# A change to a kernel

A Trainium2 kernel in Tile. Each change is traced through the code before it is run; then its result is given, and at the end why.

## The inputs

From the reference program:

~~~python
kernel_name = 'mk_conv_attn_hybrid_d2_conv_nhwc128_b553b7'
def setup_inputs(seed: int = 0):
    np.random.seed(seed)
    _w = jnp.asarray
    def _rec_inputs():
        import jax
        import jax.numpy as jnp
        _gk = jax.random.key(seed)
        x = 7.22e-05 + 1 * jax.random.normal(jax.random.fold_in(_gk, 1), (16, 64, 64, 128), jnp.float32)
        return x
    x = _rec_inputs()
    def _L0_conv_setup():
        import jax, jax.numpy as jnp
        import numpy as np
        from jax import lax
        B, H, W_DIM, C = (16, 64, 64, 128)
        KH, KW = (3, 3)
        key = jax.random.key(seed)
        k1, k2 = jax.random.split(key)
        x = jax.random.normal(k1, (B, H, W_DIM, C), dtype=jnp.float32)
        W = jax.random.normal(k2, (KH, KW, C, 2 * C), dtype=jnp.float32) * 0.05
        b = jnp.zeros((2 * C,), dtype=jnp.float32)
        return {'x': x, 'W': W, 'b': b}
    _L0_conv_all = _L0_conv_setup()
    _L0_conv_in = {k: v for k, v in _L0_conv_all.items() if k in ('W', 'b', )}
    del _L0_conv_all
    def _L1_attn_setup():
        import jax, jax.numpy as jnp
        import numpy as np
        DIM = 128
        NUM_HEADS = 8
        key = jax.random.key(seed)
        ks = jax.random.split(key, 5)
        B, L, C = (4, 16384, DIM)
        x = jax.random.normal(ks[0], (B, L, C), dtype=jnp.float32)
        w_qkv = jax.random.normal(ks[1], (C, 3 * C), dtype=jnp.float32) * C ** (-0.5)
        b_qkv = jax.random.normal(ks[2], (3 * C,), dtype=jnp.float32) * 0.02
        w_proj = jax.random.normal(ks[3], (C, C), dtype=jnp.float32) * C ** (-0.5)
        b_proj = jax.random.normal(ks[4], (C,), dtype=jnp.float32) * 0.02
        return {'x': x, 'w_qkv': w_qkv, 'b_qkv': b_qkv, 'w_proj': w_proj, 'b_proj': b_proj}
    _L1_attn_all = _L1_attn_setup()
    _L1_attn_in = {k: v for k, v in _L1_attn_all.items() if k in ('w_qkv', 'b_qkv', 'w_proj', 'b_proj', )}
    del _L1_attn_all
    def _L1_ffn_setup():
        import jax, jax.numpy as jnp
        import numpy as np
        B, S, D, E, H, O, K = (512, 2048, 128, 64, 512, 128, 8)
        key = jax.random.key(seed)
        k0, k1, k2, k3 = jax.random.split(key, 4)
        x = jax.random.normal(k0, (B, S, D), dtype=jnp.float32)
        gate_w = jax.random.normal(k1, (E, D), dtype=jnp.float32) * (1.0 / np.sqrt(D))
        gate_b = jnp.zeros((E,), dtype=jnp.float32)
        weight1 = jax.random.uniform(k2, (E, D + 1, H), dtype=jnp.float32, minval=-1.0, maxval=1.0) * (1.0 / np.sqrt(D + 1))
        weight2 = jax.random.uniform(k3, (E, H + 1, O), dtype=jnp.float32, minval=-1.0, maxval=1.0) * (1.0 / np.sqrt(H + 1))
        return {'x': x, 'gate_w': gate_w, 'gate_b': gate_b, 'weight1': weight1, 'weight2': weight2}
    _L1_ffn_all = _L1_ffn_setup()
    _L1_ffn_in = {k: v for k, v in _L1_ffn_all.items() if k in ('gate_w', 'gate_b', 'weight1', 'weight2', )}
    del _L1_ffn_all
    return {
        "x": x,
        "L0_conv_W": _L0_conv_in["W"],
        "L0_conv_b": _L0_conv_in["b"],
        "L1_attn_w_qkv": _L1_attn_in["w_qkv"],
        "L1_attn_b_qkv": _L1_attn_in["b_qkv"],
        "L1_attn_w_proj": _L1_attn_in["w_proj"],
        "L1_attn_b_proj": _L1_attn_in["b_proj"],
        "L1_ffn_gate_w": _L1_ffn_in["gate_w"],
        "L1_ffn_gate_b": _L1_ffn_in["gate_b"],
        "L1_ffn_weight1": _L1_ffn_in["weight1"],
        "L1_ffn_weight2": _L1_ffn_in["weight2"],
    }
~~~

## The kernel

This version passes the check below. Parts that the changes do not touch are left out, as marked.

~~~python
from contextlib import ExitStack
import concourse.bass as bass
import concourse.tile as tile
from concourse import mybir
from concourse.bass import ds
from concourse.masks import make_identity
from concourse._compat import with_exitstack
F32 = mybir.dt.float32
BF16 = mybir.dt.bfloat16
I32 = mybir.dt.int32
AF = mybir.ActivationFunctionType
ALU = mybir.AluOpType
AX = mybir.AxisListType
PSUM = bass.MemoryType.PSUM
DRAM = bass.MemoryType.DRAM
P = 128
B, IMG, C = 16, 64, 128
NPIX = IMG * IMG
NCH = 8
SW = IMG // NCH
CHW = NPIX // NCH
NA = CHW // P
HEADS, HD = 8, 16
E, FF = 64, 512
NH = NA * HEADS
STEPS = 32
# ... lines 27 to 32 stand in the diff
PREP_AT = [150, 154, 158, 162, 168, 182, 186, 190]
HUGE = -3.0e38
def bcast(ap, axis, n):
    shape = list(ap.shape)
    return ap.unsqueeze(axis).to_broadcast(shape[:axis] + [n] + shape[axis:])
def at_image(ap, b):
    return ap[b : b + 1] if isinstance(b, int) else ap[ds(b, 1)]
def window(k):
    return min(max(SW * k - int(REACH), 0), IMG - WIN)
@with_exitstack
def conv_attn_moe_kernel(
    ctx: ExitStack,
    tc: tile.TileContext,
    x: bass.AP,
# ... lines 47 to 57 left out
):
    nc = tc.nc
    dram = ctx.enter_context(tc.tile_pool(name="dram", bufs=1, space=DRAM))
    t2_d = dram.tile([B, NPIX, C], F32, name="t2_d")
    wt_d = dram.tile([B, E, NPIX], F32, name="wt_d")
    oe_d = dram.tile([B, E, C], F32, name="oe_d")
    const = ctx.enter_context(tc.tile_pool(name="const", bufs=1))
# ... lines 65 to 67 left out
    with ExitStack() as s:
        Images(s, tc, x, conv_w, conv_b, w_qkv, b_qkv, w_proj, b_proj, gate_w, gate_b,
               dram, t2_d, wt_d, pooled).run()
# ... lines 71 to 74 left out
class Plan:
    def __init__(self):
        self.slots = {}
    def add(self, slot, fn):
        self.slots.setdefault(slot, []).append(fn)
    def emit(self, slot):
        for fn in self.slots.get(slot, ()):
            fn()
    def emit_all(self):
        for slot in sorted(self.slots):
            self.emit(slot)
    def take(self, other, lo, hi, shift):
        for slot in sorted(other.slots):
            if lo <= slot < hi:
                for fn in other.slots[slot]:
                    self.add(slot + shift, fn)
class Images:
    def __init__(self, ctx, tc, x, conv_w, conv_b, w_qkv, b_qkv, w_proj, b_proj, gate_w, gate_b,
                 dram, t2_d, wt_d, pooled):
        self.tc, self.nc, self.x = tc, tc.nc, x
        self.t2_d, self.wt_d, self.pooled = t2_d, wt_d, pooled
# ... lines 96 to 104 stand in the diff
        self.ps_c = ctx.enter_context(tc.tile_pool(name="ps_c", bufs=1, space=PSUM))
        ps_a = ctx.enter_context(tc.tile_pool(name="ps_a", bufs=1, space=PSUM))
        self.acc = ps_a.tile([P, CHW], F32, name="acc")
        def keep(shape, name, dtype=F32):
            return cp.tile(shape, dtype, name=name)
        self.ident = ident = keep([P, P], "ident")
        make_identity(nc, ident)
        self.big = keep([P, NPIX], "big")
        self.wconv = wconv = keep([P, 9, 2, C], "wconv")
        wraw = self.big[:, : 9 * 2 * C].rearrange("p (t o) -> p t o", t=9)
        nc.sync.dma_start(wraw, conv_w.rearrange("kh kw c o -> c (kh kw) o"))
        for s in range(2):
            nc.vector.tensor_copy(wconv[:, :, s, :], wraw[:, :, s::2])
        self.cb = keep([P, 2], "cb")
        nc.sync.dma_start(self.cb, conv_b.rearrange("(c s) -> c s", s=2))
        self.wqkv = keep([P, 3 * C], "wqkv")
        nc.sync.dma_start(self.wqkv, w_qkv)
        self.bqkv = keep([P, 3, C], "bqkv")
        nc.sync.dma_start(self.bqkv, b_qkv.rearrange("(s c) -> s c", s=3).partition_broadcast(P))
        self.wproj = keep([P, C], "wproj")
        nc.sync.dma_start(self.wproj, w_proj)
        self.bproj = keep([P, C], "bproj")
        nc.sync.dma_start(self.bproj, b_proj.partition_broadcast(P))
        graw = keep([E, C], "graw")
# ... lines 129 to 132 left out
        gps = self.bank("gps")[:, 0, :E]
        nc.tensor.transpose(gps, graw, ident[:E, :E])
        nc.vector.tensor_copy(self.gate, gps)
        self.half = keep([P, NA], "half")
        nc.vector.memset(self.half, -0.5)
        self.one = keep([P, 1], "one")
        nc.vector.memset(self.one, 1.0)
        grp = keep([P, 32], "grp")
        nc.vector.tensor_reduce(grp, ident.rearrange("p (g k) -> p g k", k=4), AX.X, ALU.add)
        self.avg = keep([P, P], "avg")
        nc.vector.tensor_scalar(
            self.avg.rearrange("p (g k) -> p g k", k=4), bcast(grp, 2, 4), 0.25, None, ALU.mult
        )
# ... lines 146 to 174 stand in the diff
        nc.gpsimd.memset(pad[:, IMG + 1, :], 0.0)
        nc.gpsimd.memset(pad[:, 1 : IMG + 1, 0], 0.0)
        nc.gpsimd.memset(pad[:, 1 : IMG + 1, IMG + 1], 0.0)
        self.cd = keep([P, 2, CHW], "cd")
        self.pc = keep([P, 3, 2, CHW], "pc", BF16)
        self.farthest = keep([P, 2], "farthest")
        nc.vector.memset(self.farthest, 0.0)
        self.xl = keep([P, NA, C], "xl")
        self.gst = keep([P, NCH, nc.vector.BN_STATS_DIM], "gst")
        self.gmv = keep([P, 4], "gmv")
        self.xres = [keep([P, NA, C], f"xres{i}") for i in range(2)]
        self.t1 = [keep([P, NA, C], f"t1{i}") for i in range(2)]
        self.tr = [keep([P, CHW], f"tr{i}") for i in range(2)]
# ... lines 188 to 193 stand in the diff
        self.den = keep([P, NH, HD], "den")
        self.att = keep([P, NH, HD], "att")
        self.sc = [keep([P, 4, HD, HD], f"sc{i}") for i in range(2)]
        self.ev = keep([P, 4, HD, HD], "ev")
        self.logits = keep([E, NPIX], "logits")
        self.top8 = keep([E, 8], "top8")
        self.ntop = keep([E, 1], "ntop")
        self.ssum = keep([E, NCH], "ssum")
        self.rsum = keep([E, 1], "rsum")
        self.pool_sum = keep([P, E], "pool_sum")
    def bank(self, name):
        return self.bcp.tile([P, 2, 512], F32, name=name, tag="bc")
    def prep(self, b, turns, slot, norm_slot):
        nc, plan, st = self.nc, Plan(), {}
        xt = at_image(self.x, b).rearrange("b r w c -> (b r w) c").rearrange(
            "(t a p) c -> t p a c", a=NA, p=P)
        def load(t):
            nc.sync.dma_start(self.xl, xt[t])
        def turn(t):
            st["ps"] = self.bank("xps")
            for a in range(NA):
                nc.tensor.transpose(st["ps"][:, 0, P * a : P * (a + 1)], self.xl[:, a, :], self.ident)
        def stats(t):
            v = self.big[:, CHW * t : CHW * (t + 1)]
            nc.scalar.copy(v, st["ps"][:, 0, :])
            nc.vector.bn_stats(self.gst[:, t, :], v)
        for t, at in enumerate(turns):
            plan.add(at - 3, lambda t=t: load(t))
            plan.add(at + 0.5, lambda t=t: turn(t))
            plan.add(at + 1, lambda t=t: stats(t))
# ... lines 224 to 226 left out
        def group2():
            st["ps"] = self.bank("gps")[:, 0, :]
            nc.tensor.matmul(st["ps"][:, 0:2], self.avg, gmv[:, 0:2], start=True, stop=True)
        def group3():
            nc.vector.tensor_copy(gmv[:, 2:4], st["ps"][:, 0:2])
            nc.vector.tensor_tensor(gmv[:, 0:1], gmv[:, 0:1], gmv[:, 2:3], ALU.subtract)
            nc.vector.tensor_tensor(gmv[:, 1:2], gmv[:, 0:1], gmv[:, 0:1], ALU.mult)
        def group4():
            st["ps"] = self.bank("gps")[:, 0, :]
            nc.tensor.matmul(st["ps"][:, 0:1], self.avg, gmv[:, 1:2], start=True, stop=True)
        def group5():
            nc.vector.scalar_tensor_tensor(
                gmv[:, 3:4], st["ps"][:, 0:1], GN_EPS, gmv[:, 3:4], ALU.add, ALU.add
            )
            nc.gpsimd.tensor_tensor(gmv[:, 3:4], gmv[:, 3:4], self.half[:, 0:1], ALU.pow)
        for i, fn in enumerate((group1, group2, group3, group4, group5)):
            plan.add(slot + i + 0.5 * (i % 2), fn)
        def normalize(t):
            nc.vector.tensor_scalar(
                self.pad[:, 1 + 8 * t : 9 + 8 * t, 1 : 1 + IMG],
# ... lines 247 to 267 stand in the diff
            if t == 0:
                st["ps"] = self.ps_c.tile([P, CHW], F32, name="cps", tag="c")
            kh, kw = divmod(t, 3)
            nc.tensor.matmul(
                st["ps"], self.wconv[:, t, s, :],
                self.pad[:, kh + par : kh + par + 63 : 2, kw + 16 * col : kw + 16 * col + 16],
                start=(t == 0), stop=(t == 8),
            )
        def coords(s):
            ps, hs = st["ps"], slice(256 * s, 256 * (s + 1))
            off = ps.rearrange("p (r w t) -> p t r w", w=SW, t=2)
            cd = self.cd[:, :, hs].rearrange("p t (r w) -> p t r w", w=SW)
            cb = self.cb[:, s : s + 1]
            nc.vector.scalar_tensor_tensor(
                cd[:, 0], off[:, 0], cb, bcast(self.iot[:, 32 * s : 32 * (s + 1)], 2, SW),
                ALU.add, ALU.add,
            )
            nc.vector.scalar_tensor_tensor(
                cd[:, 1], off[:, 1], cb, bcast(self.iot[:, SW * k : SW * (k + 1)], 1, 32),
                ALU.add, ALU.add,
            )
            far = self.sm.tile([P, 1], F32, name="far")
            nc.vector.tensor_reduce(far, ps, AX.X, ALU.max, apply_absolute_value=True)
            nc.vector.tensor_tensor(
                self.farthest[:, s : s + 1], self.farthest[:, s : s + 1], far, ALU.max
# ... lines 293 to 302 stand in the diff
            nc.scalar.copy(self.pc[:, 1], self.cd)
# ... lines 304 to 314 stand in the diff
                plan.add(slot + 10 * s + t + 0.5, lambda s=s, t=t: tap(s, t))
            plan.add(slot + 10 * s + 9, lambda s=s: coords(s))
# ... lines 317 to 378 stand in the diff
        def stats():
            for a in range(NA):
                st = self.sm.tile([P, nc.vector.BN_STATS_DIM], F32, name="ln_st")
                nc.vector.bn_stats(st, src[:, a, :])
# ... lines 383 to 396 stand in the diff
            v = at_image(ap, b)
            if len(v.shape) == 4:
                v = v.rearrange("b r w c -> b (r w) c")
            return v.rearrange("b (r q h a) c -> (b q) r h (a c)", r=IMG, q=NCH, h=2)[k]
        def copy(ap, t, load):
            for h in range(2):
                at, rows = strip(ap)[:, h], t.rearrange("(r h) a c -> r h (a c)", h=2)[:, h]
                nc.sync.dma_start(*((rows, at) if load else (at, rows)))
        def add(rel, fn):
            plan.add(slot + rel, fn)
        xres, t1 = self.xres[k % 2], self.t1[k % 2]
        add(-6, lambda: copy(self.x, xres, True))
        add(0, lambda: nc.scalar.copy(self.tr[0], self.acc))
        def first():
            st["ps"] = self.bank("mps")
            for a in range(NA):
                nc.tensor.transpose(
                    st["ps"][:, 0, P * a : P * (a + 1)], self.tr[0][:, a::NA], self.ident
                )
        add(1.5, first)
# ... lines 417 to 419 left out
        self.layer_norm(t1, self.xln, plan, slot + 2)
        def turn(src, name):
            st["ps"] = self.bank(name)
            for a in range(NA):
                nc.tensor.transpose(st["ps"][:, 0, P * a : P * (a + 1)], src[:, a, :], self.ident)
        xlnT = self.tr[1].rearrange("d (a p) -> d a p", a=NA)
        add(4.5, lambda: turn(self.xln, "lps"))
        add(5, lambda: nc.scalar.copy(self.tr[1], st["ps"][:, 0, :]))
        def qkv_mm(i):
            st["q", i] = self.bank("qps")
            for a in range(2):
                nc.tensor.matmul(st["q", i][:, a, : 3 * C], xlnT[:, 2 * i + a, :], self.wqkv,
                                 start=True, stop=True)
        def qkv_add(i):
            nc.vector.tensor_tensor(
                self.qkv[:, :, 2 * i : 2 * i + 2, :].rearrange("p s a c -> p a s c"),
                st["q", i][:, :, : 3 * C].rearrange("p a (s c) -> p a s c", s=3),
                bcast(self.bqkv, 1, 2), ALU.add,
# ... lines 438 to 445 left out
        def ends():
            nc.scalar.mul(qa, qa, C ** -0.5)
            nc.vector.tensor_reduce(self.kmm[:, 0, :], ka, AX.X, ALU.max)
            nc.vector.tensor_reduce(self.kmm[:, 1, :], ka, AX.X, ALU.min)
        def scores():
            nc.gpsimd.tensor_tensor(top, qa, bcast(self.kmm[:, 0, :], 2, HD), ALU.mult)
            nc.gpsimd.tensor_tensor(den, qa, bcast(self.kmm[:, 1, :], 2, HD), ALU.mult)
# ... lines 453 to 455 left out
        add(12, lambda: nc.gpsimd.tensor_tensor(t1, t1, bcast(self.bproj, 1, NA), ALU.add))
        def score(i):
            hs, sc = slice(4 * i, 4 * (i + 1)), self.sc[i % 2]
            nc.gpsimd.tensor_tensor(sc, bcast(qa[:, hs], 3, HD), bcast(ka[:, hs], 2, HD), ALU.mult)
            nc.gpsimd.tensor_tensor(sc, sc, bcast(top[:, hs], 3, HD), ALU.subtract)
        def weigh(i):
            hs = slice(4 * i, 4 * (i + 1))
            nc.gpsimd.tensor_tensor(self.ev, self.sc[i % 2], bcast(va[:, hs], 2, HD), ALU.mult)
        ng = NH // 4
        begin = [13 + (21 * i) // 8 for i in range(ng + 1)]
        for i in range(ng + 1):
# ... lines 467 to 477 left out
            if i % 4 == 3:
                hs = slice(4 * (i - 3), 4 * (i + 1))
                add(begin[i] + 4, lambda hs=hs: nc.vector.reciprocal(den[:, hs], den[:, hs]))
        rel = begin[ng] + 3
        add(rel, lambda: nc.vector.tensor_tensor(att, att, den, ALU.mult))
        atf = att.rearrange("p (a h) d -> p a (h d)", a=NA)
        attT = self.tr[0].rearrange("d (a p) -> d a p", a=NA)
        add(rel + 2.5, lambda: turn(atf, "ops"))
        add(rel + 3, lambda: nc.scalar.copy(self.tr[0], st["ps"][:, 0, :]))
        def proj():
            st["ps"] = self.bank("pps")
            for a in range(NA):
                nc.tensor.matmul(st["ps"][:, 0, P * a : P * (a + 1)], attT[:, a, :], self.wproj,
                                 start=True, stop=True)
        def second():
            v = t1.rearrange("p a c -> p (a c)")
            nc.vector.tensor_tensor(v, st["ps"][:, 0, :], v, ALU.add)
            copy(self.t2_d, t1, False)
        add(rel + 4.5, proj)
        add(rel + 5, second)
        self.layer_norm(t1, self.xln, plan, slot + rel + 6)
# ... lines 499 to 502 left out
        xinT = self.tr[1].rearrange("d (p a) -> d p a", a=NA)
        add(rel + 9, lambda: nc.scalar.copy(
            xinT, st["ps"][:, 0, :].rearrange("d (a p) -> d p a", a=NA)))
        def gate():
            st["ps"] = self.bank("gps")
            nc.tensor.matmul(st["ps"][:E, 0, :], self.gate, self.tr[1], start=True, stop=True)
        add(rel + 10.5, gate)
        add(rel + 11, lambda: nc.scalar.activation(
            self.logits[:, CHW * k : CHW * (k + 1)], st["ps"][:E, 0, :], AF.Identity,
            bias=self.gb))
        return plan
    def tail(self, b, slot, turns):
        nc, plan, st = self.nc, Plan(), {}
        logits, mark = self.logits, self.big[:E]
        def best():
            nc.vector.max(self.top8, logits)
            nc.vector.tensor_scalar(self.ntop, self.top8[:, 0:1], -1.0, None, ALU.mult)
        def expo(k):
            ks = slice(CHW * k, CHW * (k + 1))
            nc.scalar.activation(
                logits[:, ks], logits[:, ks], AF.Exp, bias=self.ntop,
                accum_out=self.ssum[:, k : k + 1],
            )
        def choose(k):
            ks = slice(CHW * k, CHW * (k + 1))
            nc.vector.scalar_tensor_tensor(
                mark[:, ks], mark[:, ks], HUGE, logits[:, ks], ALU.is_le, ALU.mult
# ... lines 530 to 533 left out
        def scale(k):
            ks = slice(CHW * k, CHW * (k + 1))
            nc.vector.tensor_scalar(mark[:, ks], mark[:, ks], self.rsum, None, ALU.mult)
        plan.add(slot, best)
        plan.add(slot + 2, lambda: nc.vector.match_replace(mark, self.top8, logits, HUGE))
        for k in range(NCH):
            plan.add(slot + 4 + k, lambda k=k: expo(k))
            plan.add(slot + 5 + k, lambda k=k: choose(k))
            plan.add(slot + 14 + k, lambda k=k: scale(k))
        plan.add(slot + 13, total)
        plan.add(slot + 22, lambda: nc.sync.dma_start(
            at_image(self.wt_d, b).rearrange("b e n -> (b e) n"), mark))
        def load(k):
            nc.sync.dma_start(
                self.xl.rearrange("p a c -> p (a c)"),
                at_image(self.xin_d, b).rearrange("b n p f -> (b n) p f")[k])
        def turn(k):
            st["ps"] = self.bank("wps")
            for a in range(NA):
                nc.tensor.transpose(
                    st["ps"][:, 0, E * a : E * (a + 1)],
                    mark[:, CHW * k + a : CHW * (k + 1) : NA], self.ident[:E, :E],
                )
        def copy(k):
            st["wt"] = self.sm.tile([P, NA * E], F32, name="wtT", bufs=1)
            nc.scalar.copy(st["wt"], st["ps"][:, 0, : NA * E])
        def add(k):
            st["ps"] = self.bank("pacc")
            for a in range(NA):
                nc.tensor.matmul(
                    st["ps"][:, 0, :E], self.xl[:, a, :], st["wt"][:, E * a : E * (a + 1)],
                    start=(a == 0), stop=(a == NA - 1),
                )
        def keep(k):
            if k == 0:
                nc.vector.tensor_copy(self.pool_sum, st["ps"][:, 0, :E])
            else:
                nc.vector.tensor_tensor(self.pool_sum, st["ps"][:, 0, :E], self.pool_sum, ALU.add)
            if k == NCH - 1:
                nc.vector.tensor_copy(
                    self.pooled[:, :, b : b + 1] if isinstance(b, int)
                    else self.pooled[:, :, ds(b, 1)], self.pool_sum.unsqueeze(2))
        for k in range(NCH):
            for at, fn in ((-2, load), (0.5, turn), (1, copy), (2.5, add), (3, keep)):
                plan.add(turns[k] + at, lambda fn=fn, k=k: fn(k))
        return plan
    def image(self, b, before, following):
        plan = Plan()
        if before:
            for k in (6, 7):
                plan.take(self.tokens(b - 1, k, STEPS * (k + 1) + 5), SLOTS, 2 * SLOTS, -SLOTS)
            plan.take(self.tail(b - 1, 54, TAIL_AT), 0, SLOTS, 0)
# ... lines 586 to 599 stand in the diff
        with tc.manual_schedule():
            self.prep(0, range(3, 67, 8), 80, 90).emit_all()
            for t in range(8):
                self.load_rows(t)
            self.conv(0, 0).emit_all()
            self.image(0, False, True)
        with tc.For_i(1, B - 1, 1) as b:
            with tc.manual_schedule():
                self.image(b, True, True)
        with tc.manual_schedule():
            self.image(B - 1, True, False)
            last = Plan()
            for k in (6, 7):
                last.take(self.tokens(B - 1, k, STEPS * (k + 1) + 5), SLOTS, 2 * SLOTS, -SLOTS)
            last.take(self.tail(B - 1, 54, TAIL_AT), 0, SLOTS, 0)
            last.emit_all()
        self.general()
    def general(self):
        tc, nc = self.tc, self.nc
        far, cb = self.farthest, self.cb
        bias = self.sm.tile([P, 2], F32, name="bias")
        nc.vector.tensor_reduce(
            bias, cb.unsqueeze(2), AX.X, ALU.max, apply_absolute_value=True)
        nc.vector.tensor_tensor(far, far, bias, ALU.add)
        worst = self.sm.tile([P, 1], F32, name="worst")
        nc.vector.tensor_reduce(worst, far, AX.X, ALU.max)
        ps = self.bank("fps")[0:1, 0, :P]
        nc.tensor.transpose(ps, worst, self.ident)
        most = self.sm.tile([1, 1], F32, name="most")
        nc.vector.tensor_reduce(most, ps, AX.X, ALU.max)
        nc.vector.tensor_scalar(most, most, REACH, None, ALU.is_gt)
        flag = self.sm.tile([1, 1], I32, name="flag")
        nc.vector.tensor_copy(flag, most)
        over = nc.values_load(flag[0:1, 0:1], min_val=0, max_val=1)
        with tc.If(over > 0):
            red2 = self.ev.rearrange("p a b c -> p (a b c)")
            with tc.For_i(0, B, 1) as b:
                with tc.manual_schedule():
                    self.prep(b, range(3, 67, 8), 80, 90).emit_all()
                    for t in range(8):
                        self.load_rows(t)
# ... lines 641 to 684 stand in the diff
    hp = ctx.enter_context(tc.tile_pool(name="exph", bufs=2))
    pp = ctx.enter_context(tc.tile_pool(name="expp", bufs=2, space=PSUM))
    nf = FF // P
    for e0 in range(0, E, EG):
        es = slice(e0, e0 + EG)
        w1 = wp.tile([P, EG, FF], F32, name="w1")
        nc.sync.dma_start(w1, weight1[es, 0:C, :].rearrange("e d f -> d e f"))
        b1 = wp.tile([1, EG, FF], F32, name="b1")
        nc.sync.dma_start(b1, weight1[es, C : C + 1, :].rearrange("e d f -> d e f"))
        w2 = wp.tile([P, EG, nf, C], F32, name="w2")
        for e in range(EG):
            nc.scalar.dma_start(
                w2[:, e], weight2[e0 + e, 0:FF, :].rearrange("(n f) o -> f n o", f=P)
            )
        b2 = wp.tile([1, EG, C], F32, name="b2")
        nc.scalar.dma_start(b2, weight2[es, FF : FF + 1, :].rearrange("e f o -> f e o"))
        hps = pp.tile([P, EG, nf, B], F32, name="hps")
        for e in range(EG):
            for n in range(nf):
                fs = slice(P * n, P * (n + 1))
# ... lines 705 to 708 left out
        h = hp.tile([P, EG, nf, B], F32, name="h")
        nc.scalar.activation(h, hps, AF.Gelu)
        yps = pp.tile([B, EG, C], F32, name="yps")
        for e in range(EG):
            for n in range(nf):
                nc.tensor.matmul(yps[:, e, :], h[:, e, n, :], w2[:, e, n, :],
                                 start=(n == 0), stop=False)
            nc.tensor.matmul(yps[:, e, :], ones[0:1, :], b2[:, e, :], start=False, stop=True)
        y = hp.tile([B, EG, C], F32, name="y")
        nc.vector.tensor_copy(y, yps)
        nc.sync.dma_start(oe_d[:, es, :], y)
def combine(ctx, tc, t2_d, wt_d, oe_d, out):
    nc = tc.nc
    lp = ctx.enter_context(tc.tile_pool(name="cmb", bufs=3))
    pp = ctx.enter_context(tc.tile_pool(name="cmbp", bufs=4, space=PSUM))
    def strips(image):
        return image.rearrange("(r q h a) c -> r h q (a c)", r=IMG, q=NCH, h=2)
    for b in range(B):
        wt = lp.tile([E, NPIX], F32, name="wt")
        nc.scalar.dma_start(wt, wt_d[b])
        oe = lp.tile([E, C], F32, name="oe")
        nc.scalar.dma_start(oe, oe_d[b])
        t2 = lp.tile([P, NCH, NA, C], F32, name="t2c")
        rows = t2.rearrange("(r h) q a c -> r h q (a c)", h=2)
        for h in range(2):
            nc.sync.dma_start(rows[:, h], strips(t2_d[b])[:, h])
        for k in range(NCH):
            ops = pp.tile([P, NA, C], F32, name="cops")
            for a in range(NA):
                nc.tensor.matmul(ops[:, a, :], wt[:, CHW * k + a : CHW * (k + 1) : NA], oe,
                                 start=True, stop=True)
            nc.vector.tensor_tensor(t2[:, k], t2[:, k], ops, ALU.add)
        for h in range(2):
            nc.sync.dma_start(strips(out[b].rearrange("r w c -> (r w) c"))[:, h], rows[:, h])
_INS = ['x', 'L0_conv_W', 'L0_conv_b', 'L1_attn_w_qkv', 'L1_attn_b_qkv', 'L1_attn_w_proj',
        'L1_attn_b_proj', 'L1_ffn_gate_w', 'L1_ffn_gate_b', 'L1_ffn_weight1', 'L1_ffn_weight2']
_OUTS = [((B, IMG, IMG, C), 'float32')]
def kernel(**inputs):
# ... lines 747 to 753 left out
    for name in _INS:
        a = _np.ascontiguousarray(inputs[name])
        arrays[f"in_{name}_dram"] = a
        args.append(nc.dram_tensor(f"in_{name}_dram", a.shape, _mybir.dt.from_np(a.dtype), kind="ExternalInput").ap())
    for i, (shape, dtype) in enumerate(_OUTS):
        dt = _mybir.dt.from_np(_np.dtype(dtype))
        args.append(nc.dram_tensor(f"out_{i}_dram", shape, dt, kind="ExternalOutput").ap())
# ... lines 761 to 765 left out
~~~

## The check

Each version is built for the chip and then run in the instruction-level simulator with its race detector on. The run must end, and the outputs must be finite and agree with the reference within bounds. A version can fail by a data race, a semaphore race, a deadlock, NaN or inf, wrong values, a read of memory that it has not written, or a refusal by the build. The simulator fills memory that was never written with NaN and refuses most reads of bytes that still belong to an earlier tile. Tile gives a tile its slot at its first write; tiles of one tag take their slots in the order in which the code first writes them, while other ready work may be reordered; a deadlock over slots is found when the kernel is built.

## Change 1, to the kernel above

~~~diff
--- before.py
+++ after.py
@@ -27,6 +27,8 @@
 SLOTS = NCH * STEPS
 WIN = 32
 REACH = 12.0
+NSEG = (IMG // 2 + int(REACH)) * SW
+SEG0 = CHW - NSEG
 GN_EPS, LN_EPS = 1e-5, 1e-5
 EG = 4
 TAIL_AT = [86, 91, 96, 101, 115, 120, 125, 131]
@@ -96,9 +98,10 @@
         nc = tc.nc
         self.xn_d = dram.tile([C, IMG, IMG], F32, name="xn_d")
         self.xin_d = dram.tile([B, NCH, P, NA * C], F32, name="xin_d")
+        self.pc_d = dram.tile([C, 3, 2, CHW], BF16, name="pc_d")
         self.cp = cp = ctx.enter_context(tc.tile_pool(name="imgc", bufs=1))
-        self.hat = ctx.enter_context(tc.tile_pool(name="hat", bufs=3))
-        self.prp = ctx.enter_context(tc.tile_pool(name="prp", bufs=5))
+        self.hat = ctx.enter_context(tc.tile_pool(name="hat", bufs=1))
+        self.prp = ctx.enter_context(tc.tile_pool(name="prp", bufs=6))
         self.sm = ctx.enter_context(tc.tile_pool(name="sm", bufs=2))
         self.bcp = ctx.enter_context(tc.tile_pool(name="bcp", bufs=2, space=PSUM))
         self.ps_y = ctx.enter_context(tc.tile_pool(name="ps_y", bufs=2, space=PSUM))
@@ -146,29 +149,46 @@
         self.iot = keep([P, IMG], "iot")
         nc.gpsimd.iota(self.iot, [[1, IMG]], base=0, channel_multiplier=0,
                        allow_small_or_imprecise_dtypes=True)
-        self.sel = keep([97, 32, IMG], "sel", BF16)
-        self.selw = keep([97, 32, WIN], "selw", BF16)
-        for t in range(3):
-            ps = slice(32 * t, 32 * (t + 1))
-            nc.vector.tensor_copy(self.sel[ps], bcast(ident[ps, ps], 2, IMG))
-            for a in range(2):
-                chs = slice(32 * t + 16 * a, 32 * t + 16 * (a + 1))
-                nc.vector.tensor_copy(
-                    self.selw[ps].rearrange("p (t a h) n -> p t a h n", a=2, h=2)[:, :, a],
-                    bcast(ident[ps, chs].rearrange("p (t h) -> p t h", h=2), 3, WIN),
+        sgn = keep([P, IMG], "sgn", BF16)
+        nc.vector.memset(sgn[:, : IMG // 2], -1.0)
+        nc.vector.memset(sgn[:, IMG // 2 :], 1.0)
+        srow = keep([1, IMG], "srow")
+        nc.vector.tensor_scalar(
+            srow[:, : IMG // 2], self.iot[0:1, : IMG // 2], 1.0, None, ALU.add)
+        nc.vector.tensor_scalar(
+            srow[:, IMG // 2 :], self.iot[0:1, IMG // 2 :], -1.0, 1.0, ALU.mult, ALU.add)
+        srow16 = keep([1, IMG], "srow16", BF16)
+        nc.vector.tensor_copy(srow16, srow)
+        id16 = keep([16, 16], "id16", BF16)
+        nc.vector.tensor_copy(id16, ident[:16, :16])
+        ones16 = keep([1, 16], "ones16", BF16)
+        nc.vector.memset(ones16, 1.0)
+        pat = keep([P, 16], "pat", BF16)
+        nc.vector.memset(pat, 0.0)
+        for a in range(2):
+            for t in range(3):
+                nc.sync.dma_start(pat[64 * a + 16 * t : 64 * a + 16 * (t + 1)], id16)
+            nc.sync.dma_start(pat[64 * a + 48 : 64 * a + 49], ones16)
+            nc.sync.dma_start(sgn[64 * a + 48 : 64 * a + 49], srow16)
+        self.pat, self.sgn = pat, sgn
+        self.sel = keep([P, 8, 2, 2, 32], "sel", BF16)
+        for s in range(2):
+            for h in range(2):
+                nc.vector.tensor_tensor(
+                    self.sel[:, :, s, h], bcast(pat[:, h::2], 2, 32),
+                    bcast(sgn[:, 32 * s : 32 * (s + 1)], 1, 8), ALU.mult,
                 )
-        for sel, n in ((self.sel, IMG), (self.selw, WIN)):
-            nc.vector.tensor_scalar(
-                sel[96:97], bcast(self.iot[96:97, :n], 1, 32), -1.0, None, ALU.mult
-            )
-        self.parts = [keep([97, 4, 2, CHW], f"parts{i}", BF16) for i in range(2)]
+        self.selw = [keep([P, 8, 2 * WIN], f"selw{i}", BF16) for i in range(2)]
+        self.parts = [keep([P, 4, 2, CHW], f"parts{i}", BF16) for i in range(2)]
         for t in self.parts:
-            nc.vector.memset(t[96:97], 1.0)
-        self.red = keep([P, 8, 32], "red")
-        nc.vector.memset(self.red, 0.0)
-        rflat = self.red.rearrange("p t m -> p (t m)")
-        for u in range(4):
-            nc.vector.memset(rflat[32 * u : 32 * (u + 1), 16 * (u // 2) + u % 2 :: 34], -1.0)
+            nc.vector.memset(t, 1.0)
+        self.red = [keep([P, 8, 32], f"red{o}") for o in range(2)]
+        for o in range(2):
+            nc.vector.memset(self.red[o], 0.0)
+            rflat = self.red[o].rearrange("p t m -> p (t m)")
+            for u in range(4):
+                nc.vector.memset(
+                    rflat[32 * u : 32 * (u + 1), 16 * (u // 2 ^ o) + u % 2 :: 34], 1.0)
         self.xr = [keep([P, 8, IMG], f"xr{t}") for t in range(8)]
         self.pad = pad = keep([P, IMG + 2, IMG + 2], "pad")
         nc.gpsimd.memset(pad[:, 0, :], 0.0)
@@ -188,6 +208,7 @@
         self.xln = keep([P, NA, C], "xln")
         self.mv = keep([P, NA, 2], "mv")
         self.rstd = keep([P, NA], "rstd")
+        self.shift = keep([P, NA], "shift")
         self.qkv = keep([P, 3, NA, C], "qkv")
         self.kmm = keep([P, 2, NH], "kmm")
         self.top = keep([P, NH, HD], "top")
@@ -247,21 +268,46 @@
                 self.big[:, CHW * t : CHW * (t + 1)].rearrange("p (i j) -> p i j", j=IMG),
                 gmv[:, 2:3], gmv[:, 3:4], ALU.subtract, ALU.mult,
             )
-        def store(t):
-            rs = slice(32 * t, 32 * (t + 1))
-            nc.sync.dma_start(
-                self.xn_d[:, rs, :], self.pad[:, 1 + 32 * t : 33 + 32 * t, 1 : 1 + IMG]
-            )
+        pin = self.pad[:, 1 : 1 + IMG, 1 : 1 + IMG]
+        big = self.big.rearrange("p (i j) -> p i j", j=IMG)
+        mid = IMG // 2
+        def along(s):
+            if s == 0:
+                nc.vector.tensor_tensor(
+                    big[:, :, : mid - 1], pin[:, :, : mid - 1], pin[:, :, 1:mid], ALU.subtract)
+                nc.scalar.copy(big[:, :, mid - 1 : mid + 1], pin[:, :, mid - 1 : mid + 1])
+            else:
+                nc.vector.tensor_tensor(
+                    big[:, :, mid + 1 :], pin[:, :, mid + 1 :], pin[:, :, mid : IMG - 1],
+                    ALU.subtract)
+        def down(r):
+            st = self.xl.rearrange("p a c -> p (a c)").rearrange("p (i j) -> p i j", j=IMG)
+            lo, hi = 8 * r, 8 * (r + 1)
+            if r == 3:
+                nc.vector.tensor_tensor(
+                    st[:, :7], big[:, lo : hi - 1], big[:, lo + 1 : hi], ALU.subtract)
+                nc.scalar.copy(st[:, 7], big[:, hi - 1])
+            elif r == 4:
+                nc.vector.tensor_tensor(
+                    st[:, 1:], big[:, lo + 1 : hi], big[:, lo : hi - 1], ALU.subtract)
+                nc.scalar.copy(st[:, 0], big[:, lo])
+            else:
+                d = 1 if r < 4 else -1
+                nc.vector.tensor_tensor(
+                    st, big[:, lo:hi], big[:, lo + d : hi + d], ALU.subtract)
+            nc.sync.dma_start(self.xn_d[:, lo:hi, :], st)
         for t in range(NCH):
-            plan.add(norm_slot + t, lambda t=t: normalize(t))
-        for t in range(2):
-            plan.add(norm_slot + 4 + 4 * t, lambda t=t: store(t))
+            plan.add(norm_slot + t // 2, lambda t=t: normalize(t))
+            plan.add(norm_slot + 6 + 2 * t, lambda t=t: down(t))
+        for s in range(2):
+            plan.add(norm_slot + 4 + s, lambda s=s: along(s))
         return plan
     def load_rows(self, t):
-        src = self.xn_d.rearrange("(m t h) i j -> t h i m j", t=8, h=2)
-        for h in range(2):
-            self.nc.sync.dma_start(self.xr[t][64 * h : 64 * (h + 1)], src[t, h])
-    def conv(self, k, slot, first=0):
+        src = self.xn_d.rearrange("(m t h) (s i) j -> t s h i m j", t=8, h=2, s=2)
+        for q in range(4):
+            self.nc.sync.dma_start(
+                self.xr[t][32 * q : 32 * (q + 1)], src[t, q // 2, q % 2])
+    def conv(self, k, slot):
         nc, plan, st = self.nc, Plan(), {}
         par, col = divmod(k, 4)
         def tap(s, t):
@@ -293,10 +339,11 @@
             )
         def clip():
             nc.vector.tensor_scalar(self.cd, self.cd, 0.0, float(IMG - 1), ALU.max, ALU.min)
-            if first:
-                nc.vector.tensor_scalar(
-                    self.cd[:, 1], self.cd[:, 1], float(first), None, ALU.subtract
-                )
+            nc.gpsimd.tensor_tensor(
+                self.selw[k % 2].rearrange("p t (h j) -> p (t h) j", h=2),
+                bcast(self.pat, 2, WIN),
+                bcast(self.sgn[:, window(k) : window(k) + WIN], 1, 16), ALU.mult,
+            )
             nc.scalar.copy(self.pc[:, 0], self.cd)
         def part2():
             nc.vector.tensor_tensor(self.cd, self.cd, self.pc[:, 0], ALU.subtract)
@@ -304,11 +351,14 @@
         def part3():
             nc.vector.tensor_tensor(self.pc[:, 2], self.cd, self.pc[:, 1], ALU.subtract)
         def spread():
-            to = self.parts[k % 2]
-            for m in range(4):
+            nc.sync.dma_start(self.pc_d, self.pc)
+            src = self.pc_d.rearrange("(m a c) p s n -> a p c m (s n)", m=4, a=2)
+            for a in range(2):
                 for t in range(3):
+                    at = 64 * a + 16 * t
                     nc.sync.dma_start(
-                        to[32 * t : 32 * (t + 1), m], self.pc[32 * m : 32 * (m + 1), t]
+                        self.parts[k % 2][at : at + 16].rearrange("c m s n -> c m (s n)"),
+                        src[a, t],
                     )
         for s in range(2):
             for t in range(9):
@@ -317,62 +367,76 @@
         for i, fn in enumerate((clip, part2, part3, spread)):
             plan.add(slot + 20 + i, fn)
         return plan
+    def ramps(self, out, src):
+        self.nc.scalar.activation(out, src, AF.Relu, bias=self.one, scale=-1.0)
+        self.nc.scalar.activation(out, out, AF.Relu, bias=self.one, scale=-1.0)
     def sample(self, plan, after):
         nc = self.nc
-        rows, cols, prods = {}, {}, {}
-        for i in range(SLOTS + 3):
+        rows, cols, prods, ys = {}, {}, {}, {}
+        def half(j, s):
+            k, sj = divmod(j, STEPS)
+            t, m = divmod(sj, 4)
+            w0, o = window(k), m % 2
+            for u in range(4):
+                a, h = u // 2, u % 2
+                g, v = 32 * (2 * s + h), 32 * (2 * (a ^ o) + h)
+                nc.tensor.matmul(
+                    ys[j][v : v + 32, SEG0 * s : SEG0 * s + NSEG],
+                    self.xr[t][g : g + 32, 2 * m + a, w0 : w0 + WIN], rows[j][g : g + 32, a, :],
+                    start=(s == 0), stop=(s == 1),
+                )
+        for i in range(SLOTS + 4):
             k, s = divmod(i, STEPS)
-            parts = self.parts[k % 2]
+            parts, selw = self.parts[k % 2], self.selw[k % 2]
             plan.emit(i)
+            j = i - 3
+            if j + 1 < SLOTS and j + 1 >= 0:
+                ys[j + 1] = self.ps_y.tile([P, CHW], F32, name="yps", tag="y")
+                half(j + 1, 0)
+            if 0 <= j < SLOTS:
+                half(j, 1)
+                rows.pop(j)
+                prods[j] = self.prp.tile([P, CHW], F32, name="prod")
+                nc.vector.scalar_tensor_tensor(
+                    prods[j], cols[j - j % 2][:, j % 2, :], 1.0, ys.pop(j), ALU.min, ALU.mult
+                )
             if i < SLOTS:
                 t, m = divmod(s, 4)
                 ps = self.bank("rps")
                 for a in range(2):
-                    nc.tensor.matmul(
-                        ps[:, a, :], self.sel[:, 16 * a + 2 * t : 16 * a + 2 * t + 2, :],
-                        parts[:, m, 0, :], start=True, stop=True,
-                    )
-                rows[i] = self.hat.tile([P, 2, CHW], F32, name="rhat")
-                nc.scalar.activation(rows[i], ps, AF.Abs)
+                    for sg in range(2):
+                        nc.tensor.matmul(
+                            ps[64 * sg : 64 * (sg + 1), a, :NSEG],
+                            self.sel[64 * a : 64 * (a + 1), t, sg].rearrange("p h i -> p (h i)"),
+                            parts[64 * a : 64 * (a + 1), m, 0, SEG0 * sg : SEG0 * sg + NSEG],
+                            start=True, stop=True,
+                        )
+                rows[i] = self.hat.tile([P, 2, NSEG], F32, name="rhat", bufs=4)
                 if s % 2 == 0:
-                    ps = self.bank("jps")
-                    for a in range(2):
-                        nc.tensor.matmul(
-                            ps[:, a, :], self.selw[:, 4 * t : 4 * t + 4, :],
-                            parts[:, m + a, 1, :], start=True, stop=True,
-                        )
-                    cols[i] = self.hat.tile([P, 2, CHW], F32, name="chat", bufs=2)
-                    nc.scalar.activation(cols[i], ps, AF.Abs)
+                    pc = self.bank("jps")
+                    for e in range(2):
+                        for a in range(2):
+                            v = 64 * (a ^ e)
+                            nc.tensor.matmul(
+                                pc[v : v + 64, e, :], selw[64 * a : 64 * (a + 1), t],
+                                parts[64 * a : 64 * (a + 1), m + e, 1, :], start=True, stop=True,
+                            )
+                    cols[i] = self.hat.tile([P, 2, CHW], F32, name="chat", bufs=3)
+                if s % 4 == 3:
+                    nc.vector.tensor_scalar(
+                        rows[i], ps[:, :, :NSEG], 0.0, 1.0, ALU.max, ALU.min)
                 else:
-                    nc.scalar.activation(
-                        cols[i - 1], cols[i - 1], AF.Relu, bias=self.one, scale=-1.0
-                    )
-            plan.emit(i + 0.5)
-            j = i - 2
-            if 0 <= j < SLOTS:
-                kj, sj = divmod(j, STEPS)
-                t, m = divmod(sj, 4)
-                w0 = window(kj)
-                hat = rows.pop(j)
-                yps = self.ps_y.tile([P, CHW], F32, name="yps", tag="y")
-                for u in range(4):
-                    a, hp = u // 2, slice(64 * (u % 2), 64 * (u % 2) + 64)
-                    nc.tensor.matmul(
-                        yps[32 * u : 32 * (u + 1), :],
-                        self.xr[t][hp, 2 * m + a, w0 : w0 + WIN], hat[hp, a, :],
-                        start=True, stop=True,
-                    )
-                prods[j] = self.prp.tile([P, CHW], F32, name="prod")
-                nc.vector.tensor_tensor(prods[j], yps, cols[j - j % 2][:, j % 2, :], ALU.mult)
-            if i < SLOTS:
-                nc.vector.tensor_scalar(rows[i], rows[i], 1.0, 0.0, ALU.subtract, ALU.min)
+                    self.ramps(rows[i], ps[:, :, :NSEG])
+                if s % 2 == 0:
+                    nc.scalar.activation(cols[i], pc, AF.Relu)
             if 0 <= j < SLOTS and j % 4 == 3:
                 t = (j % STEPS) // 4
                 for m in range(4):
                     nc.tensor.matmul(
-                        self.acc[32 * m : 32 * (m + 1), :], self.red[:, t, :],
+                        self.acc[32 * m : 32 * (m + 1), :], self.red[m % 2][:, t, :],
                         prods.pop(j - 3 + m), start=(t == 0), stop=(t == 7),
                     )
+            plan.emit(i + 0.5)
             after(i)
     def layer_norm(self, src, dst, plan, slot):
         nc, mv, rstd = self.nc, self.mv, self.rstd
@@ -383,14 +447,16 @@
                 nc.vector.bn_aggr(mv[:, a, :], st)
             nc.vector.tensor_scalar(rstd, mv[:, :, 1], LN_EPS, None, ALU.add)
             nc.gpsimd.tensor_tensor(rstd, rstd, self.half, ALU.pow)
-        def scale():
+        def shift():
+            nc.vector.scalar_tensor_tensor(
+                self.shift, mv[:, :, 0], -1.0, rstd, ALU.mult, ALU.mult)
             for a in range(NA):
-                nc.vector.tensor_scalar(
-                    dst[:, a, :], src[:, a, :], mv[:, a, 0:1], rstd[:, a : a + 1],
-                    ALU.subtract, ALU.mult,
+                nc.scalar.activation(
+                    dst[:, a, :], src[:, a, :], AF.Identity, bias=self.shift[:, a : a + 1],
+                    scale=rstd[:, a : a + 1],
                 )
         plan.add(slot, stats)
-        plan.add(slot + 1, scale)
+        plan.add(slot + 1, shift)
     def tokens(self, b, k, slot):
         nc, plan, st = self.nc, Plan(), {}
         def strip(ap):
@@ -586,14 +652,14 @@
         for k in range(NCH):
             plan.take(self.tokens(b, k, STEPS * (k + 1) + 5), 0, SLOTS, 0)
             if k + 1 < NCH:
-                plan.take(self.conv(k + 1, STEPS * k + 4, window(k + 1)), 0, SLOTS, 0)
+                plan.take(self.conv(k + 1, STEPS * k + 4), 0, SLOTS, 0)
         if following:
             plan.take(self.prep(b + 1, PREP_AT, 193, 216), 0, SLOTS, 0)
             plan.take(self.conv(0, STEPS * (NCH - 1) + 4), 0, SLOTS, 0)
+        at = {max(242 + 2 * t, SLOTS - STEPS + 4 * t + 7): t for t in range(8)}
         def after(i):
-            t, late = divmod(i - STEPS * (NCH - 1) - 5, 4)
-            if following and late == 0 and 0 <= t < 8:
-                self.load_rows(t)
+            if following and i in at:
+                self.load_rows(at[i])
         self.sample(plan, after)
     def run(self):
         tc = self.tc
@@ -641,44 +707,45 @@
                     for k in range(NCH):
                         self.conv(k, 0).emit_all()
                         nc.vector.memset(red2[:, :512], 0.0)
-                        for h in range(2):
+                        for q in range(4):
                             for a in range(2):
                                 nc.vector.memset(
-                                    red2[64 * h : 64 * (h + 1), 48 * a + h : 512 : 66], -1.0)
+                                    red2[32 * q : 32 * (q + 1), 48 * a + q % 2 : 512 : 66], 1.0)
                         self.sample_all(k, red2)
                         self.tokens(b, k, 0).emit_all()
                     self.tail(b, 0, range(30, 70, 5)).emit_all()
     def sample_all(self, k, red2):
         nc, parts = self.nc, self.parts[k % 2]
-        for s in range(STEPS):
-            t, m = divmod(s, 4)
+        for i in range(STEPS):
+            t, m = divmod(i, 4)
             hats = []
             for c in range(2):
                 ps = self.bank("rps")
                 for a in range(2):
                     nc.tensor.matmul(
-                        ps[:, a, :], self.sel[:, 16 * a + 2 * t : 16 * a + 2 * t + 2, :],
-                        parts[:, m, c, :], start=True, stop=True,
+                        ps[:, a, :],
+                        self.sel[64 * a : 64 * (a + 1), t].rearrange("p s h i -> p (s h i)"),
+                        parts[64 * a : 64 * (a + 1), m, c, :], start=True, stop=True,
                     )
-                hats.append(self.hat.tile([P, 2, CHW], F32, name="rhat"))
-                nc.scalar.activation(hats[c], ps, AF.Abs)
-            nc.vector.tensor_scalar(hats[0], hats[0], 1.0, 0.0, ALU.subtract, ALU.min)
-            nc.scalar.activation(hats[1], hats[1], AF.Relu, bias=self.one, scale=-1.0)
+                hats.append(self.hat.tile([P, 2, CHW], F32, name="chat", bufs=3))
+                nc.vector.tensor_scalar(hats[c], ps, 0.0, 1.0, ALU.max, ALU.min)
             for a in range(2):
-                yps = self.ps_y.tile([P, CHW], F32, name="yps", tag="y")
-                for h in range(2):
-                    hp = slice(64 * h, 64 * (h + 1))
+                for s in range(2):
+                    yps = self.ps_y.tile([P, CHW], F32, name="yps", tag="y")
+                    for q in range(4):
+                        g = 32 * (2 * s + q % 2)
+                        nc.tensor.matmul(
+                            yps[32 * q : 32 * (q + 1), :],
+                            self.xr[t][g : g + 32, 2 * m + a, 32 * (q // 2) : 32 * (q // 2) + 32],
+                            hats[0][g : g + 32, a, :], start=True, stop=True,
+                        )
+                    prod = self.prp.tile([P, CHW], F32, name="prod")
+                    nc.vector.tensor_tensor(prod, hats[1][:, a, :], yps, ALU.mult)
+                    u = 2 * t + a
                     nc.tensor.matmul(
-                        yps[hp, :], self.xr[t][hp, 2 * m + a, :], hats[0][hp, a, :],
-                        start=True, stop=True,
+                        self.acc[32 * m : 32 * (m + 1), :], red2[:, 32 * u : 32 * (u + 1)], prod,
+                        start=(u == 0 and s == 0), stop=(u == 15 and s == 1),
                     )
-                prod = self.prp.tile([P, CHW], F32, name="prod")
-                nc.vector.tensor_tensor(prod, yps, hats[1][:, a, :], ALU.mult)
-                u = 2 * t + a
-                nc.tensor.matmul(
-                    self.acc[32 * m : 32 * (m + 1), :], red2[:, 32 * u : 32 * (u + 1)], prod,
-                    start=(u == 0), stop=(u == 15),
-                )
 def experts(ctx, tc, weight1, weight2, pooled, ones, oe_d):
     nc = tc.nc
     wp = ctx.enter_context(tc.tile_pool(name="expw", bufs=3))
~~~

### Trace

1. Hunks in order.
- Constants: `NSEG` = (32+12)·8 = 352, `SEG0` = 160.
- Pools: new DRAM tile `pc_d`; `hat` default bufs 1; `prp` bufs 6.
- Setup: new `sgn`, `srow`, `srow16`, `id16`, `ones16`, `pat`; `sel` [128,8,2,2,32]; two `selw` [128,8,64]; `parts` on 128 partitions; two `red`.
- New `shift`.
- `prep`: `store` becomes `along` and `down`, using `big`, `xl`, `xn_d`; new slots.
- `load_rows`: four 32-partition DMAs; `conv` loses `first`.
- `clip` writes `selw[k % 2]` on GpSimd; `spread` goes through `pc_d`.
- `sample`: `half`, tags "y", "bc", "rhat" (4), "chat" (3), "prod"; new order.
- `layer_norm` scaling on ScalarE.
- `image`: new `load_rows` slots.
- `general` and `sample_all`: new `red2` pattern and loops.

2. Setup writes. `pat` is zeroed, rows 64a+0..47 get `id16`, row 64a+48 gets ones. `sgn` row 64a+48 gets j+1 below 32 and 1−j above. `parts` rows 48..63 and 112..127 keep the memset 1.0, and `pat` is zero on rows 49..63. The selector gives (j+1)−y for j<32 and y−j+1 for j≥32, small integers exact in bf16. The DMAs are bf16 to bf16, so no cast is asked of the sync queue. In `u // 2 ^ o`, `//` binds first. Every byte of `sel` is written over s and h.

3. Mathematics. f(y) = Σ d_j·clamp: at integer y0 ≤ 31, Σ_{j≥y0}(f_j−f_{j+1}) + f_31 = f_{y0}, and the upper terms clamp(y0−j+1) vanish. At y = 31.5 it is 0.5·f_31 + 0.5·f_32. `along` copies columns 31 and 32; `down` copies row 31 (r=3, `st[:, 7]`) and row 32 (r=4, `st[:, 0]`). For r=0 rows 1..8 are read, for r=7 rows 55..62, in bounds. `ramps` gives relu(1−relu(1−x)) = clamp(x,0,1). Does the column window drop terms? Coordinates lie within 8k−12..8k+19. k=0..2 give windows 0, 0, 4; for k=2 the window ends at column 35 and x ≤ 35. k=1 has x ≤ 27 with window 0..31. k=0..5 all contain column 31; k=6 has window 32 and x ≥ 36, so the lower terms are zero. Terms outside the window carry weight zero.

4. Row segments. Pixels run r·8+w. Segment 0 covers columns 0..351 (r ≤ 43), segment 1 columns 160..511 (r ≥ 20). For r ≥ 44, y ≥ 32 and the lower weights vanish; for r ≤ 19, y ≤ 31 and the upper ones do. In `ys[j]`, `half(j, 0)` starts each quadrant v once, because v = 32(2(a^o)+h) takes 0, 32, 64, 96. `half(j, 1)` has `start=False`. The Trainium skill, "PSUM — Partial Sum Buffer", states that a first matmul clears the bits of the whole bank over its quadrants and that later matmuls overwrite where the bit is clear. Columns 160..351 add, 352..511 overwrite, and all 512 are written. The interleaved `half(j+1, 0)` goes to the other "y" tile.

5. Layouts. `xr[t]` quarter q = 2s+h matches g = 32(2s+h), and `rps` partitions 64·sg+32h+i match it. Channel 32m+16a+2t+h is `xr` index 2m+a and `pc_d` index (m a c). `pc[v : v + 64, e]` with v = 64(a^e) matches o = m%2, since m is even when `cols` is made. `red[o]` maps quadrant u to column 16(u//2^o)+2t+u%2 of slab t: offset 34t+c = 32t+2t+c. The values are consistent.

6. Row tiles in one bank. The same PSUM page warns that writes from different row tiles into one bank need synchronisation, and measured error 1004 for one bank × quadrant. Two TensorE instructions get only queue order from Tile.
- `rps`: a=0 reads rows 0..63 into bank `ps[:, 0]`, a=1 rows 64..127 into `ps[:, 1]`. Separate banks.
- `jps`: for e=0, a=0 (row tile 0) writes `pc[0:64, 0]` and a=1 (row tile 64) writes `pc[64:128, 0]` immediately after: one bank, different quadrants.
- `half(j, s)`: g alternates 64s and 64s+32 into one bank, different quadrants. The earlier code already alternated rows 0 and 64 into distinct quadrants of `yps` and passed, which shows only that disjoint quadrants are accepted.

7. Same quadrant from two row tiles, which is new. For o=0, quadrant 0 of `ys[j]` is written by rows g=0 in `half(j, 0)` and by rows g=64 in `half(j, 1)`, overlapping at columns 160..351. What orders them? `half(j, 0)` is issued at step i=j+2, `half(j, 1)` at i=j+3. Between them on TensorE stand the `rps` matmuls of step j+2, sometimes `jps` and `acc` matmuls, and `half(j+1, 0)`. `half(j+1, 0)` waits for `rows[j+1]`, whose `rps` matmuls were issued at step j+1, before `half(j, 0)`: no ordering through that. It also needs the "y" slot of `ys[j-1]`, freed by `prods[j-1]`. That VectorE read waits on completion of `half(j-1, 1)`, issued at step j+2 directly after `half(j, 0)`. The Trainium skill, "TensorE: Matmul & The Clock Gate", states that matmuls complete in program order. So `half(j, 0)` has ended before `half(j+1, 0)` starts, and `half(j, 1)` follows. For j=0 and j=SLOTS−1 the chain is absent: `ys[1]` takes a slot not tied to a previous `half`, and for j=255 `half(256, 0)` is not emitted. At i=258, `half(255, 1)` follows `half(255, 0)`, `half(254, 1)` and, at i=257, no `rps` and no `acc` (j=254 gives j%4=2). Only four matmuls lie between, with no wait on completion of `half(255, 0)` unless the builder adds one. `half(254, 1)` uses row tiles 64 and 96, as does `half(255, 1)`, while `half(255, 0)` uses 0 and 32. This is a possible bank conflict with no closing line in the code.

8. Slots. "rhat": `rows[i]` is written at step i and released by `half(i, 1)` at step i+3, emitted earlier in that step than `rows[i+3]`; four suffice. "chat": `cols[i]` lives to step i+4, three suffice. "prod": four live plus margin in six. "bc" has two slots: even steps take `rps` and `jps`, each read in its own step. Plan tiles are written at half slots and read at the next whole slot, which `plan.emit(i)` emits before `rps`. No cycle forms.

9. Timing of moved work. `selw[(k+1)%2]` is written at 32k+24 and last read in chunk k−1. `normalize` runs at 216..219 and `conv(7)` taps end at 196+18.5 = 214.5. `along` runs at 220 and 221, `down` at 222..236, and `conv(0)` taps begin at 228.5. `xl` is free after the turn at 190.5. `load_rows` slots: max(242+2t, 231+4t) = 242, 244, 246, 248, 250, 252, 255, 259. `xr[7]` is last read by `half(255, 1)` at i=258, and i runs to 259. `xr[6]`: j=251, i=254, before 255. `xr[5]`: j=247, i=250. All follow their readers.

10. SBUF. Growth per partition: `red` +1 KiB, `prp` +2 KiB, `sel`/`selw` 2+2 KiB against 4+2. `hat` goes from 12+8 KiB to 11+12 KiB. Net about +4.5 KiB; the full total needs lines left out.

11. `layer_norm` uses fp32 pointer scale and bias written just before. `sample_all` is built but skipped, as offsets stay below 12; tag and bufs of "chat" agree.

12. Weighing. Values, slots and first writes close. The open access is the accumulation into one bank × quadrant from two row tiles, ordered in steady state but not at j=0 and j=255. No fault is certain on every schedule; this one is the first possible, and the forecast is a PSUM race.

Verdict before the run: it fails with a data race (chance of passing: 50 in 100).

### Result

The version failed with a data race.

~~~text
PsumBankConflict: PSUM bank conflict (core 0): PE WRITE(yps_426) and the earlier PE WRITE(yps_426) both use PSUM bank 4, partitions 0-31, and nothing orders them: the earlier instruction is PE instruction #78 and engine PE is only synchronized with PE instructions through #77. PSUM collision: two Tensor Engine matmuls from different row tiles (stationary operands at SBUF partitions 0 and 64, tiling mode 32x32) write the same PSUM bank quadrant (partitions 0-31 and 0-31) without ordering. The PE array runs different row tiles of one tiling mode concurrently; on trn2 this is NRT error 1004 (PSUM_COLLISION) at 4 or more fp32 columns per matmul and silently wrong sums at 1-2 columns.
Prior Instruction I-427 :  PE Matmult wait:S[Activation_49]>=15 out=[dt.float32@yps_426_set:[[512, 32], [1, 352]]] in=[dt.float32@rhat_408_set:[[704, 32], [1, 352]], dt.float32@xr0_179_set:[[512, 32], [1, 32]]] start_tensor_calc=True stop_tensor_calc=False tile_size=(32, 32) tile_position=(0, 0) 
Current Instruction I-451 :  PE Matmult out=[dt.float32@yps_426_set+160:[[512, 32], [1, 352]]] in=[dt.float32@rhat_408_set+45056:[[704, 32], [1, 352]], dt.float32@xr0_179_set+32768:[[512, 32], [1, 32]]] start_tensor_calc=False stop_tensor_calc=True tile_size=(32, 32) tile_position=(64, 0) 
~~~

## Trying a fix

Step 7 found this at j=0: instruction #78, I-427, is `half(0, 0)` on row tile 0, and I-451 is `half(0, 1)` on row tile 64, both in `yps_426`, bank 4, partitions 0-31. Sync reaches only #77; j=255 has the same gap.

~~~diff
--- before.py
+++ after.py
@@ -395,4 +395,7 @@
                 half(j + 1, 0)
             if 0 <= j < SLOTS:
+                if j in (0, SLOTS - 1):
+                    edge = rows[j][:, :, 0:1]
+                    nc.vector.tensor_scalar(edge, edge, 1.0, None, ALU.min)
                 half(j, 1)
                 rows.pop(j)
~~~

The in-place minimum covers both `a` slices and all partitions, so it waits for every read by `half(j, 0)`, and `half(j, 1)` waits for its write. That orders both open ends; the slot release orders the others. The row weights are at most 1, so values stay. No tile or slot is added. The remaining risk is a second fault in the large change that the early stop hid. Chance of passing: 82 in 100.

The patched version stopped with an error in the simulator.

~~~text
RuntimeError: I-452: start=False matmul into yps_426 accumulates into some of its elements and overwrites others (their has_written bits differ): an earlier matmul of the group wrote a different footprint
~~~

### A second try, on top of the first

The race of the first try is gone: the run now reaches I-452 in `yps_426`, and a fault that the race hid shows. Each matmul of `half(j, 0)` starts its quadrant and sets the written-bits of columns 0..351 only; its clear leaves 352..511 unset. The matmul of `half(j, 1)` on that quadrant has `start=False` and spans 160..511: 192 columns accumulate and 160 overwrite within one instruction. Step 4 described that mixture and took it as accepted; the simulator refuses it. The line is the slice `SEG0 * s : SEG0 * s + NSEG` with s=1. A repair can give every matmul one state of the bits. Cutting segment 1 at column `NSEG` does so without a zeroing matmul, and keeps both shortened segments. `rps` and `sample_all` write whole footprints, so they need nothing.

~~~diff
--- before.py
+++ after.py
@@ -378,12 +378,15 @@
             t, m = divmod(sj, 4)
             w0, o = window(k), m % 2
+            cuts = (SEG0, NSEG, CHW) if s else (0, NSEG)
             for u in range(4):
                 a, h = u // 2, u % 2
                 g, v = 32 * (2 * s + h), 32 * (2 * (a ^ o) + h)
-                nc.tensor.matmul(
-                    ys[j][v : v + 32, SEG0 * s : SEG0 * s + NSEG],
-                    self.xr[t][g : g + 32, 2 * m + a, w0 : w0 + WIN], rows[j][g : g + 32, a, :],
-                    start=(s == 0), stop=(s == 1),
-                )
+                for lo, hi in zip(cuts, cuts[1:]):
+                    nc.tensor.matmul(
+                        ys[j][v : v + 32, lo:hi],
+                        self.xr[t][g : g + 32, 2 * m + a, w0 : w0 + WIN],
+                        rows[j][g : g + 32, a, lo - SEG0 * s : hi - SEG0 * s],
+                        start=(s == 0), stop=(hi == CHW),
+                    )
         for i in range(SLOTS + 4):
             k, s = divmod(i, STEPS)
~~~

Columns 160..351 have set bits and only accumulate; 352..511 have clear bits and only overwrite, so each instruction is uniform and all 512 columns are written. The slot release and the edge write still order the row tiles. Two risks remain: the simulator may want a start for the overwriting piece, and later parts of the large change have not yet run. No space is added; passing looks likelier than not. Chance of passing: 77 in 100.

The patched version passed the check.

The run bears out both causes: the patched version passes, though it was not run on a chip. The edge write cures the race at j=0 and j=255, and no run tested the j=255 part alone. The split keeps the shortened segments. By the chip's per-element rule it stores the same sums as the mixed write did, so the split only satisfies the simulator's check and mends no fault of the chip. The price is four more matmuls in each `half(j, 1)`, and at the two ends its freedom to start before VectorE has written `edge`.

## Why change 1 failed

The rule is in the message and in the Trainium skill, "PSUM — Partial Sum Buffer": TensorE writes from different row tiles of one tiling mode into one bank × quadrant must be synchronised by software. Before the change, each `yps` quadrant was written once, by one row tile.

The second rule is the simulator's: here a matmul with `start=False` must find the written-bits of all its elements alike. The same page gives the chip's behaviour element by element, adding where the bit is set and overwriting where it is clear.

A chip raises error 1004 if writes of the first kind overlap at 4 or more fp32 columns per matmul, as these have; whether these two overlap in time has not been tried.

The trace in hindsight. Step 7 decided it: it named the rows 0 and 64 writing quadrant 0 of `ys[j]` and the missing chain at j=0, though it worked through j=255 in more detail. Step 12 is false in "No fault is certain on every schedule": the checker tests for ordering, and at j=0 none exists; the simulator's refusal of the mixed write does not depend on the schedule either. The patched version adds no order for j=1 to 254, so its pass bears out the steady-state chain of step 7. Step 4 took the mixed `start=False` write as good; by the chip's rule it is, but the simulator refused it. Step 11 guessed the offsets, and step 10 rested on left-out lines. The patched version keeps `jps`, the slots and the layouts, which settles steps 5, 6, 8 and 9 for the check, except for the skipped `sample_all`.

To carry over. When two TensorE writes from different row tiles of one tiling mode go to one bank × quadrant, in one accumulation group or not, check that a wait on completion or an explicit drain orders them. Check the first and last trips separately, because the slot-release waits of the steady state are missing there. For the simulator, check also that each `start=False` matmul finds all its elements' written-bits alike; the chip decides element by element.
